# A change to a kernel

A Trainium2 kernel in Tile. Each change is traced through the code before it is run; then its result is given, and at the end why.

## The inputs

From the reference program:

~~~python
kernel_name = 'mk_decoder_preln_d2_seqx_r8_95ce6c'
~~~

The reference program's inputs, by name, type and shape:

~~~text
x: float32 [64, 128, 128]
ctx_512: float32 [64, 77, 64]
L0_attn_Wqkv: float32 [128, 384]
L0_attn_bqkv: float32 [384]
L0_attn_Wout: float32 [128, 128]
L0_attn_bout: float32 [128]
L0_attn_omega: float32 [2, 16, 8, 32]
L0_attn_quad_nodes: float32 [2]
L0_attn_quad_weights: float32 [2]
L0_xattn_Wq: float32 [128, 1024]
L0_xattn_Wk: float32 [64, 1024]
L0_xattn_Wv: float32 [64, 1024]
L0_xattn_Wo: float32 [1024, 128]
L0_xattn_bo: float32 [128]
L0_ffn_wqkv: float32 [2, 128, 1536]
L0_ffn_q_scale: float32 [2, 64]
L0_ffn_k_scale: float32 [2, 64]
L0_ffn_wo: float32 [2, 512, 128]
L0_ffn_ln_g: float32 [2, 128]
L0_ffn_ln_b: float32 [2, 128]
L0_ffn_w1: float32 [2, 128, 682]
L0_ffn_b1: float32 [2, 682]
L0_ffn_w2: float32 [2, 341, 128]
L0_ffn_b2: float32 [2, 128]
L1_attn_norm_weight: float32 [128]
L1_attn_fwd_W_in: float32 [772, 128]
L1_attn_fwd_conv_w: float32 [512, 4]
L1_attn_fwd_conv_b: float32 [512]
L1_attn_fwd_dt_bias: float32 [4]
L1_attn_fwd_A_log: float32 [4]
L1_attn_fwd_D: float32 [4]
L1_attn_fwd_norm_w: float32 [256]
L1_attn_fwd_W_out: float32 [128, 256]
L1_attn_bwd_W_in: float32 [772, 128]
L1_attn_bwd_conv_w: float32 [512, 4]
L1_attn_bwd_conv_b: float32 [512]
L1_attn_bwd_dt_bias: float32 [4]
L1_attn_bwd_A_log: float32 [4]
L1_attn_bwd_D: float32 [4]
L1_attn_bwd_norm_w: float32 [256]
L1_attn_bwd_W_out: float32 [128, 256]
L1_attn_proj_W: float32 [128, 256]
L1_attn_proj_b: float32 [128]
L1_xattn_Wq: float32 [128, 128]
L1_xattn_bq: float32 [128]
L1_xattn_Wk: float32 [64, 128]
L1_xattn_bk: float32 [128]
L1_xattn_Wv: float32 [64, 128]
L1_xattn_bv: float32 [128]
L1_xattn_Wo: float32 [128, 128]
L1_xattn_bo: float32 [128]
L1_ffn_W1: float32 [16, 128, 64]
L1_ffn_b1: float32 [16, 64]
L1_ffn_W2: float32 [16, 64, 128]
L1_ffn_b2: float32 [16, 128]
L1_ffn_Wr: float32 [128, 16]
L1_ffn_br: float32 [16]
~~~

## The kernel

This version passes the check below. Parts that the changes do not touch are left out, as marked.

~~~python
import math
from contextlib import ExitStack
import numpy as np
import concourse.bass as bass
import concourse.tile as tile
from concourse import mybir
F32 = mybir.dt.float32
BF16 = mybir.dt.bfloat16
F32R = mybir.dt.float32r
AF = mybir.ActivationFunctionType
ALU = mybir.AluOpType
AX = mybir.AxisListType
PSUM = bass.MemoryType.PSUM
P = 128
NBATCH = 64
T = 128
CK = 77
CB = 4
W = CB * T
LOG_SET = "natural_log_exp_and_others"
SILU_SET = "silu_and_others"
NOSYNC = mybir.DependencyInfo(mybir.DependencyClass.NoSync, mybir.DependencyReason.DATA)
BIG = 2.0 ** 100
W1, W2, W3 = (2, 2, 1)
R1, R2, R3, R4, UB = (3, 1, 1, 1, 2)
Q1, Q2, Q3 = (3, 2, 2)
U5, VB = (9, 3)
TG = ((0, 0), (0, 1), (0, 2), (0, 3))
PT = ((0, 2), (1, 2), (1, 3))
P1 = 11
AH = (2, 2, 3, 2, 4)
LB, XB, YB, ZD, PH, CO = (3, 3, 4, 3, 5, 7)
SO, OF = (12, 0)
E1, E2, E3 = (2, 4, 0)
RB, Y1, Y2 = (5, 4, 1)
FB = 3
LAG = 2
D1, D2, D3, D4 = (3, 1, 3, 1)
SIDES = ("left", "right")
def layout(inputs):
# ... lines 41 to 45 left out
    nb = ctx.shape[0]
# ... lines 47 to 56 left out
    om = np.zeros((4, 8, 8, 2, 2, 32), z)
    for h in range(16):
        om[h % 4, :, h // 2, h % 2] = f["L0_attn_omega"][:, h].transpose(1, 0, 2)
    d["a_om"] = np.tile(om.reshape(32, 8, P), (4, 1, 1))
    d["a_s"] = f["L0_attn_quad_nodes"].reshape(1, 2)
    d["a_sp"] = np.tile(np.repeat(f["L0_attn_quad_nodes"], 32), 2).reshape(P, 1)
    d["a_wp"] = np.tile(np.repeat(f["L0_attn_quad_weights"], 32), 2).reshape(P, 1)
# ... lines 64 to 133 left out
    d["k_eye4"] = np.tile(eye, (1, 4))
    d["k_ends"] = np.stack([i != 0, i != P - 1], 1).astype(z)
    d["k_bsel"] = np.tile(np.eye(32, dtype=z), (3, 1))
# ... lines 137 to 144 left out
    d["k_idx"] = (16.0 - np.arange(16)).astype(z).reshape(1, 16)
    half = np.arange(0, 64, 2, dtype=np.float32)
    inv = 1.0 / 10000.0 ** (half / 64)
    tt = np.arange(P, dtype=np.float32)
    fr = (tt[:, None] * inv[None]).astype(np.float32)
    base = (half + 0.4 * 64) / (1.4 * 64)
    sc = base[None] ** (((tt - 64) / 32.0)[:, None])
    cos, sin = np.cos(fr), np.sin(fr)
    tab = np.zeros((P, 2, 2, 2, 32), np.float64)
    for j, (s, g) in enumerate(((sc, 8.0), (1.0 / sc, 1.0))):
        tab[:, 0, j, 0] = cos * s * g
        tab[:, 0, j, 1] = cos * s * g
        tab[:, 1, j, 0] = -sin * s * g
        tab[:, 1, j, 1] = sin * s * g
    d["k_rot"] = tab.astype(z)
    return {k: np.ascontiguousarray(v) for k, v in d.items()}
class Steps:
    def __init__(self):
        self.jobs = []
    def add(self, start, gen):
        self.jobs.append((start, len(self.jobs), gen))
    def run(self):
        jobs = sorted(self.jobs, key=lambda j: j[:2])
        live, step, k = [], 0, 0
        while live or k < len(jobs):
            while k < len(jobs) and jobs[k][0] <= step:
                live.append(jobs[k][2])
                k += 1
            nxt = []
            for g in live:
                try:
                    next(g)
                    nxt.append(g)
                except StopIteration:
                    pass
            live = nxt
            step += 1
def build(tc, a, out, nb=NBATCH, blocks="123456"):
    nc = tc.nc
    act = nc.scalar.activation
    V, G = nc.vector, nc.gpsimd
    ctr = [0]
    cur = {}
    def nm(s):
        ctr[0] += 1
        return f"{s}_{ctr[0]}"
    def t(shape, tag, dt=F32, bufs=None):
        return cur["wk"].tile(list(shape), dt, tag=tag, name=nm(tag), bufs=bufs)
    def ps(tag, dt=F32):
        n, banks = cur["ps_n"][tag]
        shape = [P, 512] if banks == 1 else [P, banks, 512]
        if dt == BF16:
            shape = [P, 1024]
        return cur["ps"].tile(shape, dt, tag=tag, name=nm(tag), bufs=n)
    def mm(o, l, r, start=True, stop=True, **k):
        return nc.tensor.matmul(o, lhsT=l, rhs=r, start=start, stop=stop, **k)
    def mm3(o, l, r, start=True, stop=True):
        mm(o, l[0], r[0], start, False)
        mm(o, l[0], r[1], False, False)
        mm(o, l[1], r[0], False, stop)
    def tr(o, i, ident):
        return nc.tensor.transpose(o, i, ident)
    def wt(shape, name, dt=F32):
        return cur["w"].tile(list(shape), dt, tag=name, name=name)
    def load(name, eng=None):
        ap = a[name]
        x = wt(ap.shape, name)
        (eng or nc.sync).dma_start(x, ap)
        return x
    def brow(name, shape):
        x = wt([P] + list(shape), name)
        nc.sync.dma_start(x, a[name].to_broadcast([P] + list(shape)))
        return x
    def cast(x, name, dt, shape=None):
        y = wt(shape or x.shape, name, dt)
        V.tensor_copy(y, x)
        return y
    def wsplit(parts, shape, name):
        hi, lo = wt(shape, name + "h", F32R), wt(shape, name + "l", F32R)
        for x, ix in parts:
            V.tensor_copy(hi[ix], x)
            V.tensor_tensor(lo[ix], x, hi[ix], ALU.subtract)
        return hi, lo
    def pair(x, name):
        n = x.shape[1]
        y = wt([P, 2 * n], name, F32R)
        V.tensor_copy(y[:, :n], x)
        V.tensor_tensor(y[:, n:], x, y[:, :n], ALU.subtract)
        return y
    def mmpair(o, l, w):
        n = w.shape[1] // 2
        mm(o, l[0], w, stop=False)
        mm(o[:, :n], l[1], w[:, :n], start=False)
    def stage(ap):
        x = t(ap.shape, "stage", bufs=1)
        nc.sync.dma_start(x, ap)
        return x
    def split(x, shape, tag, bufs=None, eng=None):
        hi, lo = t(shape, tag + "h", F32R, bufs), t(shape, tag + "l", F32R, bufs)
        nc.scalar.copy(hi, x)
        V.tensor_tensor(lo, x, hi, ALU.subtract)
        return hi, lo
    def rsqrt(o, i, bias):
        act(o, i, AF.Ln, bias=bias)
        act(o, o, AF.Exp, scale=-0.5)
    late = tc.keep_in_program_order
    def after(ins, prev):
        for p in prev:
            tc.add_manual_dep(ins.ins, p.ins.name, NOSYNC, reason="table sets")
        return ins
    def back_to_log():
        with tc.high_priority():
            tc.keep_in_program_order(nc.scalar.preload_act_table_set(LOG_SET))
    st = ExitStack()
    pp = st.enter_context(tc.tile_pool(name="pp", bufs=1))
    cur["w"] = pp
    nc.scalar.preload_act_table_set(LOG_SET)
    xt = pp.tile([P, nb, P], F32, tag="xt", name="xt")
    xin = a["x"].rearrange("b t d -> t b d")
    xout = out.rearrange("b t d -> t b d")
    for c in range(0, nb, CB):
        nc.sync.dma_start(xt[:, c:c + CB], xin[:, c:c + CB])
    eye = load("k_eye")
    eps5, tiny = wt([P, 1], "eps5"), wt([P, 1], "tiny")
    V.memset(eps5, 1e-5)
    V.memset(tiny, 1e-37)
    eyeb = cast(eye, "eyeb", BF16)
    def ln_stats(src):
        s6, mv, r = t([P, CB, 6], "ln6"), t([P, CB, 2], "lnmv"), t([P, CB], "lnr")
        for b in range(CB):
            V.bn_stats(s6[:, b], src[b])
            V.bn_aggr(mv[:, b], s6[:, b])
        rsqrt(r, mv[:, :, 1], eps5)
        return mv, r
# ... lines 279 to 290 left out
    def xs(c):
        return [xt[:, c + b] for b in range(CB)]
    def add_bias(c, row):
        v = xt[:, c:c + CB]
        G.tensor_tensor(v, v, row.unsqueeze(1).to_broadcast([P, CB, P]), ALU.add)
    def add_out(c, p):
        v = xt[:, c:c + CB].rearrange("p b d -> p (b d)")
        V.tensor_tensor(v, p, v, ALU.add)
    chunks = list(range(0, nb, CB))
    class Block:
        ahead = 0
        def __init__(s):
            s.d, s.first = {}, None
        def begin(s, pool):
            s.first = s.pro(chunks[0])
            for _ in range(s.ahead):
                keep, cur["wk"] = cur["wk"], pool
                next(s.first)
                cur["wk"] = keep
                yield
        def start(s, c):
            return s.first if s.first and c == chunks[0] else s.pro(c)
    class Ahead:
        def __init__(s, pool):
            s.pool = pool
        def tile(s, shape, dt, tag, name, bufs):
            return s.pool.tile(shape, dt, tag="ahead_" + tag, name=name, bufs=1)
    class B1(Block):
        psum = {"fp": (2, 1), "s": (3, 1), "u": (1, 1), "a": (2, 1)}
        def load(s):
            s.w, s.bqk, s.om = load("a_w"), load("a_b"), load("a_om")
            s.sp, s.wp, s.wo, s.tri, s.blk = (load(n) for n in ("a_sp", "a_wp", "a_wo", "k_tri", "k_blk"))
            s.bv, s.bo, s.sr = brow("a_bv", [P]), brow("a_bo", [P]), brow("a_s", [2])
        def setup(s):
            s.w2 = wsplit([(s.w[:, 0:256], slice(None))], [P, 256], "aw")
            s.blk = cast(s.blk, "ablk", F32R)
            s2, rs = wt([P, 2], "s2"), wt([P, 2], "rs2")
            V.tensor_scalar(s2, s.sr, 0.0, 2.0, ALU.max, ALU.mult)
            rsqrt(rs, s2, tiny)
            V.tensor_tensor(s2, s2, rs, ALU.mult)
            v = s.om.rearrange("p g (h r m) -> p (g h) r m", h=2, r=2)
            V.tensor_tensor(v, v, s2.unsqueeze(1).unsqueeze(3).to_broadcast([P, 16, 2, 32]), ALU.mult)
            s.omx = wt([P, 8, P], "omx", F32R)
            V.tensor_copy(s.omx, s.om)
            V.tensor_tensor(s.omx[64:], s.om[64:], s.omx[64:], ALU.subtract)
            cw, sq, s.fb, s.lo, s.hi = (wt([P, 1], n) for n in ("cw", "sqc", "fb", "flo", "fhi"))
            V.tensor_scalar(cw, s.wp, 0.0, 1.0 / 32.0, ALU.max, ALU.mult)
            act(s.fb, cw, AF.Ln, bias=tiny)
            act(sq, s.fb, AF.Exp, scale=-0.5)
            V.tensor_tensor(sq, sq, cw, ALU.mult)
            V.scalar_tensor_tensor(s.fb, s.fb, 0.5, s.sp, ALU.mult, ALU.subtract)
            V.tensor_scalar(s.lo, sq, math.exp(-20.0), None, ALU.mult)
            V.tensor_scalar(s.hi, sq, math.exp(20.0), None, ALU.mult)
            s.va = []
            for i in range(3):
                x = wt([P, CB, 16, 32], f"va{i}")
                G.memset(x, 0.0)
                G.memset(x[:, :, :, 8:9], 1.0)
                s.va.append(x)
        def pro(s, c):
# ... lines 351 to 394 left out
            for k in range(4):
                x, r = t([P, 2, W], "qx", F32R, 6), slice(32 * k, 32 * k + 32)
                for u, v in enumerate((hi, lo, hi, lo)):
                    nc.sync.dma_start(x[32 * u:32 * u + 32].bitcast(F32), v[r].bitcast(F32))
                d["qx"].append(x)
            d["o"] = t([P, CB, 16, 8], "otok")
        def unit(s, c, g):
            d = s.d[c]
            f = t([P, 2, W], "feat", bufs=FB)
            for j in (1, 0):
                fp = ps("fp")
                mm(fp, s.omx[:, g], d["qx"][g // 2][:, j])
                act(f[:, j], fp, AF.Exp, bias=s.fb)
            V.tensor_scalar(f, f, s.lo, s.hi, ALU.max, ALU.min)
            for _ in range(W1):
                yield
            am, sc = t([P, 2, CB, T], "am", bufs=3), [ps("s"), ps("s")]
            for b in range(CB):
                bs = slice(b * T, (b + 1) * T)
                for hh in range(2):
                    r = slice(64 * hh, 64 * hh + 64)
                    mm(sc[hh][:, bs], f[r, 1, bs], f[r, 0, bs])
            for hh in range(2):
                V.tensor_tensor(am[:, hh], sc[hh].rearrange("p (k t) -> p k t", k=CB),
                                s.tri.unsqueeze(1).to_broadcast([P, CB, T]), ALU.mult)
            for _ in range(W2):
                yield
            if g % 2 == 0:
                d["u"] = ps("u")
            u = d["u"]
            for b in range(CB):
                for hh in range(2):
# ... lines 427 to 456 left out
        def emit(s, S, hook):
            for i, c in enumerate(chunks):
                S.add(8 * i, s.start(c))
                for g in range(8):
                    S.add(8 * i + P1 + g, s.unit(c, g))
            S.add(8 * max(len(chunks) - 2, 0) + 9, hook)
    def softmax8(sc, scale, n):
        m, d = t([P, 2, 4], "mx", bufs=4), t([P, 8], "dn", bufs=4)
        p = t([P, 8, n], "prob", bufs=3)
# ... lines 466 to 476 left out
    def normalise(p, d, n):
        V.tensor_reduce(d, p, AX.X, ALU.add)
        V.reciprocal(d, d)
        G.tensor_tensor(p, p, d.unsqueeze(2).to_broadcast([P, 8, n]), ALU.mult)
# ... lines 481 to 488 left out
    class B2(Block):
        psum = {"B": (5, 1), "a": (3, 1)}
        ahead = AH[0]
        def load(s):
            s.bo = brow("c_bo", [P])
        def setup(s):
            A, B = t([P, 8, P], "qx", bufs=6), t([P, 8, P], "qx", bufs=6)
            def part(name, q):
                ap = a[name][:, 8 * q:8 * q + 8]
                x = t(ap.shape, "am", bufs=3)
                nc.sync.dma_start(x, ap)
                return x
            for q in range(2):
                wq, wk = part("c_wqT", q), part("c_wkT", q)
                p1 = ps("a")
                for h in range(8):
                    mm(p1[:, h * 64:(h + 1) * 64], wq[:, h], wk[:, h])
                nc.scalar.copy(A[:, 4 * q:4 * q + 4], p1.rearrange("p (g m) -> p g m", g=4))
                wv, wo = part("c_wvT", q), part("c_wo", q)
                p2 = ps("a")
                for h in range(8):
                    mm(p2[64 * (h % 2):64 * (h % 2) + 64, (h // 2) * P:(h // 2 + 1) * P], wv[:, h], wo[:, h])
                nc.scalar.copy(B[:, 4 * q:4 * q + 4], p2.rearrange("p (g m) -> p g m", g=4))
            s.A = wsplit([(A, slice(None))], A.shape, "cAs")
            s.B = wsplit([(B, slice(None))], B.shape, "cBs")
# ... lines 514 to 533 left out
            sc = [ps("B"), ps("B")]
# ... lines 535 to 569 left out
        def emit(s, S, hook):
            for i, c in enumerate(chunks):
                S.add(8 * i, s.start(c))
                for k in range(8):
                    S.add(8 * i + 8 + k, s.unit(c, k // 2, k % 2))
            S.add(8 * max(len(chunks) - 2, 0) + 9, hook)
    class B3(Block):
        psum = {"B": (5, 1), "a": (3, 1)}
        ahead = AH[1]
        def load(s):
            s.wo, s.w2 = load("f_wo"), load("f_w2")
            s.lg, s.lb, s.b1, s.b2 = (load(n) for n in ("f_lg", "f_lb", "f_b1", "f_b2"))
        def setup(s):
            s.rot = wt([P, 2, 2, 2, 64], "rot")
            krot, qsr = stage(a["k_rot"]), t([P, 2, 2, 64], "stage2", bufs=1)
            nc.sync.dma_start(qsr, a["f_qs"].to_broadcast([P, 2, 2, 64]))
            for l in range(2):
                for j in range(2):
                    V.tensor_tensor(s.rot[:, l, 0, j], krot[:, 0, j].rearrange("p a d -> p (a d)"),
                                    qsr[:, l, j], ALU.mult)
                    for u in range(2):
                        V.tensor_tensor(s.rot[:, l, 1, j, 32 * u:32 * u + 32], krot[:, 1, j, u],
                                        qsr[:, l, j, 32 - 32 * u:64 - 32 * u], ALU.mult)
            s.band = cast(stage(a["k_band"]), "band", BF16)
            parts = []
            for l in range(2):
                w1 = t([P, 6, P], "stage1")
                nc.sync.dma_start(w1, a["f_w1"][:, l])
                p1 = ps("a")
                for g in range(6):
                    mm(p1[:, g:g + 1], w1[:, g], s.lb[:, l:l + 1])
                V.tensor_tensor(s.b1[:, l], p1[:, 0:6], s.b1[:, l], ALU.add)
                V.tensor_scalar(w1, w1, s.lg[:, l:l + 1], None, ALU.mult)
                parts.append((w1, (slice(None), l)))
            s.w1 = wsplit(parts, [P, 2, 6, P], "w1s")
            s.wqkv = wsplit(((stage(a["f_wqkv"][:, l]), (slice(None), l)) for l in range(2)), [P, 2, 1536], "wqs")
        def halves(s, y):
            return [y[0:64, :, 0:T], y[64:128, :, 1:T + 1]]
# ... lines 608 to 627 left out
        def unit(s, c, l, b):
            d = s.d[c]
            hs = [x[:, b] for x in d["hs"]]
            qk, v = [ps("B"), ps("B")], ps("a")
# ... lines 632 to 650 left out
            G.tensor_tensor(t1, t1, t2, ALU.add)
            act(n2, n2, AF.Ln, bias=tiny)
            act(n2, n2, AF.Exp, scale=-0.5)
            V.tensor_scalar(n2, n2, 1e12, None, ALU.min)
            tv = t1.rearrange("p j h d -> p (j h) d")
            G.tensor_tensor(tv, tv, n2.unsqueeze(2).to_broadcast([P, 16, 64]), ALU.mult)
            for _ in range(D1):
                yield
            qkT = t([P, 2, 4, T], "qkT", bufs=1)
            for j in range(2):
                tp = ps("B")
                for g in range(4):
                    tr(tp[:, g * T:(g + 1) * T], t1[:, j, 2 * g:2 * g + 2].rearrange("p h d -> p (h d)"), eye)
                nc.scalar.copy(qkT[:, j].rearrange("p g t -> p (g t)"), tp)
            for _ in range(D2):
                yield
            sc = [ps("B"), ps("B")]
            for i in range(2):
                mm(sc[i], eyeb, s.band.unsqueeze(1).to_broadcast([P, 4, P]), stop=False)
            for g in range(4):
                for i in range(2):
                    r = slice(64 * i, 64 * i + 64)
                    mm(sc[i][:, g * T:(g + 1) * T], qkT[r, 0, g], qkT[r, 1, g], start=False, stop=g == 3)
            p, dn = softmax8(sc, 1.0, T)
            normalise(p, dn, T)
            for _ in range(D3):
                yield
            pt = transp8(p, T, "B")
            for _ in range(D4):
                yield
            u = ps("a")
            for g in range(4):
                for i in range(2):
# ... lines 684 to 690 left out
        def ffn(s, c, l):
# ... lines 692 to 707 left out
            hs = split(to_feat(h), [P, W], "fT", 1)
            yield
            gl = ag = t([P, 3, W], "gl", bufs=1)
            for g in range(3):
                pg = ps("a")
                mm3(pg, [x[:, l, 3 + g] for x in s.w1], hs)
                act(gl[:, g], pg, AF.Identity, bias=s.b1[:, l, 3 + g:4 + g])
                if g == 1:
                    yield
            tc.keep_in_program_order(act(gl, gl, AF.Gelu))
            back_to_log()
            for g in range(3):
                pg = ps("a")
                mm3(pg, [x[:, l, g] for x in s.w1], hs)
                V.scalar_tensor_tensor(ag[:, g], pg, s.b1[:, l, g:g + 1], gl[:, g], ALU.add, ALU.mult)
                if g == 0:
                    yield
            yield
            w = ps("a")
            for g in range(3):
# ... lines 728 to 761 left out
    class B4(Block):
        psum = {"c": (3, 1), "a": (1, 1), "x": (1, 1), "g": (1, 1), "y": (2, 1)}
        ahead = AH[2]
        def load(s):
            s.nw, s.wdt, s.cw, s.cb, s.dd, s.gw = (
                load(n) for n in ("m_nw", "m_wdt", "m_cw", "m_cb", "m_d", "m_gw"))
            s.dtb, s.al, s.pb = brow("m_dtb", [8]), brow("m_al", [8]), brow("m_pb", [P])
            s.eye4, s.ends, s.bself = load("k_eye4"), load("k_ends"), load("k_bsel")
        def setup(s):
            act(s.al, s.al, AF.Exp)
            V.tensor_scalar(s.al, s.al, -1.0, None, ALU.mult)
            s.bsel = cast(s.bself, "bselb", BF16)
            s.F = wt([P, 2, 2, P], "mF")
            x = t([P, 8, P], "probT", bufs=2)
            wo, pw = x[:, 0:4].rearrange("p (d j) m -> p d j m", d=2), x[:, 4:6]
            nc.sync.dma_start(wo, a["m_wout"])
            nc.sync.dma_start(pw, a["m_pw"])
            for d in range(2):
                for j in range(2):
                    p1 = ps("a")
                    mm(p1[:, :P], wo[:, d, j], pw[:, d])
                    V.tensor_scalar(s.F[:, d, j], p1[:, :P], s.gw[:, d, j:j + 1], None, ALU.mult)
            V.tensor_scalar(s.wdt, s.wdt, s.nw, None, ALU.mult)
            s.win, s.wf = {}, {}
            for d in range(2):
                x = t([P, 8, P], "probT", bufs=2)
                nc.sync.dma_start(x[:, 0:6], a["m_win"][:, d])
                V.tensor_scalar(x[:, 0:6], x[:, 0:6], s.nw, None, ALU.mult)
                full = [g for g in range(4) if (d, g) in PT]
                part = [k for k in range(6) if k - 2 not in full]
                w = wsplit([(x[:, k], (slice(None), i)) for i, k in enumerate(part)], [P, len(part), P], f"win{d}")
                for i, k in enumerate(part):
                    s.win[d, k] = [y[:, i] for y in w]
                for g in full:
                    r = t([P, 8, P], "probT", bufs=2)[:, 0:4]
                    nc.sync.dma_start(r, a["m_cwr"][d:d + 1, g].to_broadcast([P, 4, P]))
                    V.tensor_tensor(r, r, x[:, g + 2:g + 3].to_broadcast([P, 4, P]), ALU.mult)
                    s.wf[d, g] = wsplit([(r, slice(None))], [P, 4, P], f"wf{d}{g}")
            s.wdt = pair(s.wdt, "wdts")
            s.one = wt([P, 1], "one")
            V.memset(s.one, 1.0 / 256)
            s.zero = wt([P, CB + 1, 4], "zero")
            V.memset(s.zero, 0.0)
            s.logs, s.silus, s.ready, s.count = [], [], [], 0
        def log(s, *a, **k):
            if s.count:
                s.logs.append(lambda: act(*a, **k))
            else:
                s.silus.append(act(*a, **k))
        def wait(s):
            n = s.count
            while s.count == n > 0:
                yield
        def cluster(s):
            done = s.silus
            if s.count:
                with tc.high_priority():
                    ld = after(nc.scalar.preload_act_table_set(LOG_SET), s.silus)
                done = [after(f(), [ld]) for f in s.logs]
            with tc.high_priority():
                if s.count < s.total - 1:
                    s.ready = [after(nc.scalar.preload_act_table_set(SILU_SET), done)]
            s.logs, s.silus = [], []
            s.count += 1
            yield
        def silu(s, o, i, **k):
            s.silus.append(after(act(o, i, AF.Silu, **k), s.ready))
        def pro(s, c):
            D = s.d[c] = {}
            s6, mv, vr = t([P, CB, 6], "ln6"), t([P, CB, 2], "lnmv", bufs=3), t([P, 2, CB], "lnvr", bufs=3)
            for b in range(CB):
                V.bn_stats(s6[:, b], xt[:, c + b])
                V.bn_aggr(mv[:, b], s6[:, b])
            V.tensor_scalar(vr[:, 0], mv[:, :, 1], 1e-5, None, ALU.add)
            V.tensor_scalar(vr[:, 1], vr[:, 0], 1e-5, None, ALU.mult)
            V.tensor_tensor(vr[:, 1], vr[:, 1], mv[:, :, 1], ALU.add)
            s.log(vr, vr, AF.Ln)
            s.log(vr, vr, AF.Exp, scale=-0.5)
            yield from s.wait()
            yield
# ... lines 842 to 902 left out
        def conv(s, c, d, g):
            D = s.d[c]
# ... lines 905 to 940 left out
        def ssd(s, c, d, b):
            D = s.d[c]
# ... lines 943 to 948 left out
            L = t([P, 4 * T], "L", bufs=LB)
# ... lines 950 to 1002 left out
            for b in range(CB):
                V.scalar_tensor_tensor(xt[:, c + b], o[:, b * P:(b + 1) * P], rr[:, b:b + 1], xt[:, c + b],
                                       ALU.mult, ALU.add)
        def emit(s, S, hook):
            n, m = len(chunks), OF if s.first else OF + s.ahead
            for i, c in enumerate(chunks):
                S.add(8 * max(i - 2, 0) + (m if i > 2 else 0), s.start(c))
                for k in range(8):
                    S.add(8 * i + CO + k + m, s.conv(c, k // 4, k % 4))
                    S.add(8 * i + SO + k + m, s.ssd(c, k // 4, k % 4))
            s.total = n + (SO + 10 + E1 + E2) // 8 + 1
            for i in range(s.total):
                S.add(8 * i + PH + m, s.cluster())
            S.add(8 * (n - 1) + 10 + m, hook)
    class B5(Block):
        psum = {"s": (3, 1), "p": (2, 1), "u": (1, 1), "a": (2, 1)}
        ahead = AH[3]
        def load(s):
            s.wq, s.bq, s.wk, s.bk, s.wv, s.wo, s.sel4, s.quad = (
                load(n) for n in ("i_wq", "i_bq", "i_wk", "i_bk", "i_wv", "i_wo", "k_sel4", "k_quad"))
            s.bv, s.bo = brow("i_bv", [P]), brow("i_bo", [P])
        def setup(s):
            s.bq4 = wt([P, 4], "bq4")
            V.tensor_scalar(s.bq4, s.quad, s.bq, None, ALU.mult)
            s.vi = []
            for i in range(VB):
                x = wt([CK, CB, 16, 32], f"vi{i}")
                G.memset(x, 0.0)
                s.vi.append(x)
        def pro(s, c):
            d = s.d[c] = {}
# ... lines 1034 to 1094 left out
        def emit(s, S, hook):
            for i, c in enumerate(chunks):
                S.add(8 * i, s.start(c))
                for k in range(8):
                    S.add(8 * i + U5 + k, s.unit(c, k // 2, k % 2))
            S.add(8 * max(len(chunks) - 2, 0) + 9, hook)
    class B6(Block):
        psum = {"p": (4, 1), "o": (2, 1), "a": (2, 1)}
        ahead = AH[4]
        def load(s):
            s.b2f, s.wr, s.b1f = load("e_b2"), load("e_wr"), load("e_b1")
            s.br, s.idx = brow("e_br", [16]), brow("k_idx", [16])
        def pieces(s, x, shape, name):
            r = []
            for i in range(3):
# ... lines 1110 to 1114 left out
            return r
        def setup(s):
            s.sel = cast(stage(a["k_esel"]), "eselb", BF16)
            s.w1 = wsplit([(stage(a["e_w1"]), slice(None))], [P, 8, P], "ew1s")
            s.w2 = wsplit([(stage(a["e_w2"]), slice(None))], [P, 8, P], "ew2s")
            s.wr = pair(s.wr, "ewrs")
            one, s.mone, s.sb2 = wt([16, 1], "eone"), wt([P, 1], "emone"), wt([P, 1], "esb2")
            V.memset(one, 1.0)
            V.memset(s.mone, -1.0)
            p1 = ps("a")
            mm(p1[:, 0:1], s.b2f, one)
            V.tensor_copy(s.sb2, p1[:, 0:1])
            V.tensor_scalar(s.b1f, s.b1f, -1.0, None, ALU.mult)
            for i, x in enumerate(s.pieces(s.b1f, [1, 8, P], "eb1p")):
                nc.sync.dma_start(s.sel[64 + i:65 + i], x)
            s.b2 = wt([P, P], "eb2x", BF16)
            G.memset(s.b2, 0.0)
            for i, x in enumerate(s.pieces(s.b2f, [16, P], "eb2p")):
                nc.sync.dma_start(s.b2[16 * i:16 * i + 16], x)
            s.gt = []
            for i in range(3):
                x = wt([P, CB, P], f"egt{i}")
                G.memset(x, 0.0)
                s.gt.append(x)
        def pro(s, c):
# ... lines 1140 to 1155 left out
            for k in range(2):
# ... lines 1157 to 1160 left out
                V.tensor_reduce(m2, cd, AX.X, ALU.max)
                V.tensor_tensor(o, cd, m2.unsqueeze(2).to_broadcast(S3), ALU.is_ge)
                oh.append(o)
                if k == 0:
                    curl = t(S3, "e_l2")
# ... lines 1166 to 1169 left out
            yield
            yield
            gp = to_feat(gt)
            d["gn"] = t([P, W], "gn", BF16)
            act(d["gn"], gp, AF.Identity, bias=s.mone)
        def unit(s, c, g):
            d = s.d[c]
            p1 = ps("p")
            mm3(p1, [w[:, g] for w in s.w1], d["h"], stop=False)
            mm(p1, s.sel[:, g], d["gn"], start=False)
            hi, lo = t([P, W], "erh", F32R, RB), t([P, W], "erl", F32R, RB)
            act(hi, p1, AF.Relu)
            V.scalar_tensor_tensor(lo, p1, 0.0, hi, ALU.max, ALU.subtract)
            for _ in range(Y1):
                yield
            if g == 0:
                d["o"] = ps("o")
                mm(d["o"], s.b2, d["gn"], stop=False)
            mm3(d["o"], [w[:, g] for w in s.w2], (hi, lo), start=False, stop=g == 7)
            if g < 7:
                return
            y = t([P, W], "eo")
            act(y, d["o"], AF.Identity, bias=s.sb2)
            for _ in range(Y2):
                yield
            add_out(c, to_feat(y.rearrange("p (b t) -> p b t", b=CB)))
            nc.sync.dma_start(xout[:, c:c + CB], xt[:, c:c + CB])
        def emit(s, S, hook):
            for i, c in enumerate(chunks):
                S.add(8 * i, s.start(c))
                for g in range(8):
                    S.add(8 * i + 8 + g, s.unit(c, g))
            S.add(8 * max(len(chunks) - 2, 0) + 9, hook)
    seq = [k() for i, k in enumerate((B1, B2, B3, B4, B5, B6)) if str(i + 1) in blocks]
    wpools = {}
    def open_w(i):
        wpools[i] = tc.tile_pool(name=f"w{i}", bufs=1, side=SIDES[i % 2])
        cur["w"] = wpools[i].__enter__()
        seq[i].load()
    def setup_later(i):
        yield
        if i < len(seq):
            keep = cur["w"]
            cur["w"] = wt_pool[i]
            seq[i].setup()
            cur["w"] = keep
            yield
            yield from seq[i].begin(Ahead(wt_pool[i]))
    wt_pool = {}
    open_w(0)
    wt_pool[0] = cur["w"]
    with tc.tile_pool(name="ps0", bufs=1, space=PSUM) as p0, tc.tile_pool(name="wk_", bufs=2, side=SIDES[1]) as wk0:
        cur["wk"] = wk0
        cur["ps"], cur["ps_n"] = p0, {"a": (2, 1)}
        seq[0].setup()
    for i, blk in enumerate(seq):
        if i + 1 < len(seq):
            open_w(i + 1)
            wt_pool[i + 1] = cur["w"]
        with tc.tile_pool(name=f"wk{i}", bufs=2, side=SIDES[(i + 1) % 2]) as wk, \
                tc.tile_pool(name=f"ps{i + 1}", bufs=1, space=PSUM) as pq:
            cur["wk"], cur["ps"], cur["ps_n"] = wk, pq, blk.psum
            S = Steps()
            blk.emit(S, setup_later(i + 1))
            S.run()
        wpools[i].__exit__(None, None, None)
    if "6" not in blocks:
        nc.sync.dma_start(xout, xt)
    st.close()
def kernel(**inputs):
    import concourse.bacc as bacc
    from concourse.bass_utils import run_bass_kernel_spmd
    d = layout(inputs)
    nc = bacc.Bacc("TRN2", target_bir_lowering=False, num_devices=1)
    aps = {n: nc.dram_tensor(n, v.shape, mybir.dt.from_np(v.dtype), kind="ExternalInput").ap() for n, v in d.items()}
    out = nc.dram_tensor("out", (NBATCH, T, P), F32, kind="ExternalOutput").ap()
    with tile.TileContext(nc) as tc:
        build(tc, aps, out)
    r = run_bass_kernel_spmd(nc, [d], core_ids=[0])
    return r.results[0]["out"]
~~~

## The check

Each version is built for the chip and then run in the instruction-level simulator with its race detector on. The run must end, and the outputs must be finite and agree with the reference within bounds. A version can fail by a data race, a semaphore race, a deadlock, NaN or inf, wrong values, a read of memory that it has not written, or a refusal by the build. The simulator fills memory that was never written with NaN and refuses most reads of bytes that still belong to an earlier tile. Tile gives a tile its slot at its first write; tiles of one tag take their slots in the order in which the code first writes them, while other ready work may be reordered; a deadlock over slots is found when the kernel is built.

## Change 1, to the kernel above

~~~diff
--- before.py
+++ after.py
@@ -19,7 +19,7 @@
 W = CB * T
 LOG_SET = "natural_log_exp_and_others"
 SILU_SET = "silu_and_others"
-NOSYNC = mybir.DependencyInfo(mybir.DependencyClass.NoSync, mybir.DependencyReason.DATA)
+GELU_SET = "gelu_and_others"
 BIG = 2.0 ** 100
 W1, W2, W3 = (2, 2, 1)
 R1, R2, R3, R4, UB = (3, 1, 1, 1, 2)
@@ -158,6 +158,330 @@
         tab[:, 1, j, 1] = sin * s * g
     d["k_rot"] = tab.astype(z)
     return {k: np.ascontiguousarray(v) for k, v in d.items()}
+ENGINES = ("PE", "DVE", "ACT", "POOL", "SP", "ACTQ")
+SETS = {AF.Exp: LOG_SET, AF.Ln: LOG_SET, AF.Silu: SILU_SET, AF.Gelu: GELU_SET}
+SYNC = 35.0
+SWITCH = 200.0
+STICK = 3000.0
+GROUP = 900.0
+def box(ap):
+    dims = list(ap.ap)
+    row = dims[0][0]
+    if len(dims) == 1 or row == 0:
+        return ap.tensor.name, 0, 1 << 30, 0, 1 << 30
+    p0, f0 = divmod(ap.offset, row)
+    lo = hi = f0
+    for st, n in dims[1:]:
+        if st < 0:
+            lo += st * (n - 1)
+        else:
+            hi += st * (n - 1)
+    return ap.tensor.name, p0, p0 + dims[0][1], lo, hi + 1
+def cols(ap):
+    return math.prod(n for _, n in list(ap.ap)[1:])
+def in_psum(ap):
+    return ap.space == PSUM
+def is_ap(x):
+    return hasattr(x, "ap") and hasattr(x, "offset")
+class Op:
+    def __init__(s, eng, name):
+        s.eng, s.name, s.calls = eng, name, []
+        s.reads, s.writes, s.deps = [], [], set()
+        s.occ = s.lat = 0.0
+        s.part = s.set = s.key = None
+        s.dual = False
+        s.out, s.tiles = [], []
+class Queue:
+    def __init__(s, rec, eng, real):
+        s.rec, s.eng, s.real = rec, eng, real
+    def __getattr__(s, name):
+        f = getattr(s.real, name)
+        return lambda *a, **k: s.rec.add(s.eng, name, f, a, k)
+class Recorder:
+    def __init__(s, tc):
+        s.tc, nc = tc, tc.nc
+        s.tensor, s.vector = Queue(s, "PE", nc.tensor), Queue(s, "DVE", nc.vector)
+        s.scalar, s.gpsimd = Queue(s, "ACT", nc.scalar), Queue(s, "POOL", nc.gpsimd)
+        s.sync = Queue(s, "SP", nc.sync)
+        s.ops, s.tiles, s.slots, s.last = [], {}, {}, None
+        s.set, s.held = None, set()
+        s.joined = False
+        s.time = 0.0
+        s.log = []
+    def alloc(s, pool, shape, dt, tag, name, bufs, default):
+        x = pool.tile(list(shape), dt, tag=tag, name=name, bufs=bufs)
+        n = bufs or default
+        slot = s.slots.setdefault((id(pool), tag), [n, [], []])
+        slot[2].append(x.tensor.name)
+        s.tiles[x.tensor.name] = [slot, [], [], []]
+        return x
+    def join(s, on):
+        s.joined = on
+        s.last = None
+    def cut(s):
+        s.last = None
+    def cost(s, o, eng, name, a, k):
+        if eng == "PE":
+            out, l = a[0], k["lhsT"] if name == "matmul" else a[1]
+            n, big = cols(out), l.dtype in (F32, F32R)
+            if name == "transpose":
+                c = max(0.85 * n * (1 if big else 0.5), 56.0)
+            elif l.dtype == F32:
+                c = 2 * max(0.838 * n, 0.84 * cols(l))
+            elif l.dtype == F32R:
+                c = max(0.457 * n, 0.84 * cols(l))
+            else:
+                c = max(0.422 * n, 0.44 * cols(l))
+            up = lambda v: 32 if v <= 32 else 64 if v <= 64 else 128
+            part = up(list(l.ap)[0][1]), up(cols(l))
+            pos = (box(l)[1] if part[0] < 128 else 0), (box(out)[1] if part[1] < 128 else 0)
+            return c, 165.0, part, pos
+        out = a[0]
+        n = max([cols(out)] + [cols(x) for x in a[1:] if is_ap(x)])
+        psum = any(is_ap(x) and in_psum(x) for x in list(a) + list(k.values()))
+        aps = sum(is_ap(x) and cols(x) == 1 and cols(out) > 1 for x in list(a[2:]) + list(k.values()))
+        if eng == "ACT":
+            c = (37 if psum else 88) + 0.838 * n + 98 * aps
+            return c, 125.0, None, None
+        if eng == "DVE":
+            o.dual = not psum
+            sb = sum(is_ap(x) for x in a[1:])
+            if name == "bn_stats":
+                o.dual, c = False, 177
+            elif name == "bn_aggr":
+                o.dual, c = False, 81
+            elif name == "reciprocal":
+                o.dual, c = False, 62 + 6.2 * n
+            elif name == "tensor_reduce":
+                o.dual, c = False, 62 + 1.042 * n
+            elif name == "tensor_tensor_scan":
+                c = 65 + 2.083 * n
+            elif name in ("tensor_scalar", "tensor_copy") and not psum:
+                c = 66 + 0.52 * n + 60 * aps
+            elif name == "memset":
+                o.dual, c = False, 32 + 0.5 * n
+            else:
+                c = 64 + 1.043 * n + 30 * aps
+            return c, 84.0, None, None
+        if eng == "POOL":
+            if name == "memset":
+                return 30 + 0.85 * n, 70.0, None, None
+            bc = any(is_ap(x) and list(x.ap)[-1][0] == 0 for x in a[1:])
+            return 60 + (1.8 if bc else 2.27) * n, 48.0, None, None
+        nbytes = 4 * cols(out) * list(out.ap)[0][1]
+        return (450.0 if eng == "SP" else 60.0), 2000.0 + nbytes / 150.0, None, None
+    def add(s, eng, name, f, a, k):
+        k = {x: y for x, y in k.items()}
+        if eng in ("ACT", "POOL") and name == "dma_start":
+            e2 = "ACT" if eng == "ACT" else "POOL"
+            o = s.new(e2, name, f, a, k)
+            o.occ, o.lat = 60.0, 2500.0
+            return o
+        return s.new(eng, name, f, a, k)
+    def new(s, eng, name, f, a, k):
+        o = Op(eng, name)
+        dma = name == "dma_start"
+        c, extra, part, pos = s.cost(o, "SP" if dma else eng, name, a, k)
+        w = [a[0]] + [v for x, v in k.items() if x == "accum_out"]
+        r = [x for x in list(a[1:]) + [v for x, v in k.items() if x != "accum_out"] if is_ap(x)]
+        if eng == "PE" and name == "matmul" and not k.get("start", True):
+            r.append(a[0])
+        if eng == "ACT" and name == "activation":
+            o.set = SETS.get(a[2])
+        o.part = part
+        if eng == "PE":
+            dt = k["lhsT"].dtype if name == "matmul" else a[1].dtype
+            key = a[0].tensor.name, part
+            p = s.last
+            more = c
+            if p is not None and pos not in p.run:
+                more = max(0.0, c - max(p.run.values())) + 7.0
+            if p is not None and p.part == part and (s.joined or (p.key == key and p.occ + more <= GROUP)):
+                o = p
+                if pos in o.run:
+                    o.run = {}
+                o.run[pos] = c
+                o.occ += more
+            else:
+                o.run, o.occ = {pos: c}, c
+            o.key = key
+        else:
+            o.occ = c
+        o.lat = o.occ + extra
+        if o.calls == []:
+            s.ops.append(o)
+        o.calls.append((f, a, k))
+        o.reads += [box(x) for x in r]
+        o.writes += [box(x) for x in w]
+        s.last = o if eng == "PE" else None
+        return o
+    def edges(s):
+        hit = lambda x, y: x[1] < y[2] and y[1] < x[2] and x[3] < y[4] and y[3] < x[4]
+        for i, o in enumerate(s.ops):
+            o.idx = i
+        known = {}
+        for o in s.ops:
+            for b in o.reads:
+                t = s.tiles.get(b[0])
+                if t is None:
+                    continue
+                for p, c in t[1]:
+                    if hit(b, c):
+                        o.deps.add(p)
+            for b in o.writes:
+                t = s.tiles.get(b[0])
+                if t is None:
+                    continue
+                for p, c in t[1] + t[2]:
+                    if hit(b, c):
+                        o.deps.add(p)
+            for b in o.writes:
+                t = s.tiles.get(b[0])
+                if t is not None:
+                    t[3].append(o)
+                    inside = lambda c: b[1] <= c[1] and c[2] <= b[2] and b[3] <= c[3] and c[4] <= b[4]
+                    t[1] = [x for x in t[1] if x[0] is o or not inside(x[1])] + [(o, b)]
+                    t[2] = [x for x in t[2] if x[0] is o or not inside(x[1])]
+            for b in o.reads:
+                t = s.tiles.get(b[0])
+                if t is not None:
+                    t[2].append((o, b))
+                    t[3].append(o)
+            o.deps.discard(o)
+        for name, t in s.tiles.items():
+            users = set(t[3])
+            for o in users:
+                o.tiles.append(name)
+            t[4:] = [len(users), 0.0]
+        for slot in s.slots.values():
+            slot[3:] = [[x for x in slot[2] if s.tiles[x][4]]]
+    def order(s):
+        s.edges()
+        ops = s.ops
+        left, ready = {}, {}
+        live = set(map(id, ops))
+        for o in ops:
+            o.deps = {p for p in o.deps if id(p) in live}
+            for p in o.deps:
+                p.out.append(o)
+            left[o.idx] = len(o.deps)
+            ready[o.idx] = s.time
+        scale = 1.0
+        tot = max(sum(o.occ for o in ops if o.eng == e) for e in ENGINES)
+        scale = tot / max(len(ops), 1)
+        cand = {e: [] for e in ENGINES}
+        for o in ops:
+            if not left[o.idx]:
+                cand[o.eng].append(o)
+        free = {e: s.time for e in ENGINES}
+        part, aset, pool_end = None, s.set, s.time
+        done, start = [], {}
+        held, place = s.held, {}
+        def room(o):
+            t, need = 0.0, {}
+            for x in o.tiles:
+                if x not in held:
+                    slot = s.tiles[x][0]
+                    need[id(slot)] = need.get(id(slot), 0) + 1
+                    if len(slot[1]) + slot[3].index(x) + 1 > slot[0]:
+                        return None
+                    if len(place.get(id(slot), ())) >= slot[0]:
+                        t = max(t, sorted(place[id(slot)])[need[id(slot)] - 1])
+            return t
+        while len(done) < len(ops):
+            best = None
+            assert any(cand.values()), "a cycle"
+            for e in ENGINES:
+                c, st, f = [], [], free[e]
+                for o in cand[e]:
+                    r = room(o)
+                    if r is not None:
+                        c.append(o)
+                        st.append(max(f, r, ready[o.idx], pool_end if o.dual else 0.0))
+                if not c:
+                    continue
+                t0 = min(st)
+                pick = None
+                for o, t in zip(c, st):
+                    if t > t0 + 1e-6:
+                        continue
+                    k = o.idx * scale
+                    if e == "PE" and o.part != part:
+                        k += STICK
+                    if e == "ACT" and o.set and o.set != aset:
+                        k += 2 * STICK
+                    if pick is None or k < pick[0]:
+                        pick = k, o
+                if best is None or t0 < best[0]:
+                    best = t0, e, pick[1]
+            if not best:
+                sch = set(map(id, done))
+                for o in ops:
+                    if id(o) not in sch and any(x.startswith("t1_24") or x.startswith("B_42") for x in o.tiles):
+                        print("left", o.eng, o.idx, o.name, o.tiles, [(p.idx, p.eng, p.name, p.tiles) for p in o.deps if id(p) not in sch])
+                for e in ENGINES:
+                    for o in cand[e]:
+                        print("stuck", e, o.idx, o.name, o.writes[:1], [x for x in o.tiles if x not in held])
+                for (_, tag), slot in s.slots.items():
+                    if len(slot[1]) >= slot[0] and len(slot[1]) and any(s.tiles[x][4] for x in slot[1]):
+                        print("full", tag, slot[0], [(x, s.tiles[x][4]) for x in slot[1]])
+            assert best, "no place for any tile"
+            t, e, o = best
+            cand[e].remove(o)
+            extra = 0.0
+            if e == "PE":
+                if o.part != part:
+                    extra = SWITCH
+                part = o.part
+            if e == "ACT" and o.set:
+                if o.set != aset:
+                    extra = 1290.0
+                aset = o.set
+            free[e] = t + extra + o.occ
+            end = t + extra + o.lat
+            if e == "POOL":
+                pool_end = end
+            start[o.idx] = t
+            for x in o.tiles:
+                tl = s.tiles[x]
+                slot = tl[0]
+                if x not in held:
+                    held.add(x)
+                    slot[1].append(x)
+                    slot[2].remove(x)
+                    slot[3].remove(x)
+                    pl = place.setdefault(id(slot), [])
+                    if len(pl) >= slot[0]:
+                        pl.remove(min(pl))
+                tl[4] -= 1
+                tl[5] = max(tl[5], end)
+                if not tl[4] and x in slot[1]:
+                    slot[1].remove(x)
+                    place[id(slot)].append(tl[5])
+            done.append(o)
+            for q in o.out:
+                ready[q.idx] = max(ready[q.idx], end + (SYNC if q.eng != e else 0.0))
+                left[q.idx] -= 1
+                if not left[q.idx]:
+                    cand[q.eng].append(q)
+        s.sim = [(start[o.idx], o) for o in done]
+        s.time = max(free.values())
+        return done
+    def flush(s):
+        E = mybir.EngineType
+        done = s.order()
+        with s.tc.manual_schedule(engines={E.PE, E.DVE, E.Activation, E.Pool, E.SP}):
+            for o in done:
+                if o.set and o.set != s.set:
+                    s.tc.nc.scalar.preload_act_table_set(o.set)
+                    s.set = o.set
+                for f, a, k in o.calls:
+                    f(*a, **k)
+        s.log.append((s.time, {e: sum(o.occ for o in done if o.eng == e) for e in ENGINES}))
+        s.ops, s.last = [], None
+        for t in s.tiles.values():
+            t[1:] = [[], [], []]
+            t[0][1].clear()
 class Steps:
     def __init__(self):
         self.jobs = []
@@ -180,7 +504,8 @@
             live = nxt
             step += 1
 def build(tc, a, out, nb=NBATCH, blocks="123456"):
-    nc = tc.nc
+    nc = Recorder(tc)
+    build.rec = nc
     act = nc.scalar.activation
     V, G = nc.vector, nc.gpsimd
     ctr = [0]
@@ -189,13 +514,15 @@
         ctr[0] += 1
         return f"{s}_{ctr[0]}"
     def t(shape, tag, dt=F32, bufs=None):
-        return cur["wk"].tile(list(shape), dt, tag=tag, name=nm(tag), bufs=bufs)
+        if isinstance(cur["wk"], Ahead):
+            return nc.alloc(cur["wk"].pool, shape, dt, "ahead_" + tag, nm(tag), 1, 1)
+        return nc.alloc(cur["wk"], shape, dt, tag, nm(tag), bufs, 2)
     def ps(tag, dt=F32):
         n, banks = cur["ps_n"][tag]
         shape = [P, 512] if banks == 1 else [P, banks, 512]
         if dt == BF16:
             shape = [P, 1024]
-        return cur["ps"].tile(shape, dt, tag=tag, name=nm(tag), bufs=n)
+        return nc.alloc(cur["ps"], shape, dt, tag, nm(tag), n, n)
     def mm(o, l, r, start=True, stop=True, **k):
         return nc.tensor.matmul(o, lhsT=l, rhs=r, start=start, stop=stop, **k)
     def mm3(o, l, r, start=True, stop=True):
@@ -205,15 +532,15 @@
     def tr(o, i, ident):
         return nc.tensor.transpose(o, i, ident)
     def wt(shape, name, dt=F32):
-        return cur["w"].tile(list(shape), dt, tag=name, name=name)
+        return nc.alloc(cur["w"], shape, dt, name, name, None, 1)
     def load(name, eng=None):
         ap = a[name]
         x = wt(ap.shape, name)
         (eng or nc.sync).dma_start(x, ap)
         return x
-    def brow(name, shape):
+    def brow(name, shape, eng=None):
         x = wt([P] + list(shape), name)
-        nc.sync.dma_start(x, a[name].to_broadcast([P] + list(shape)))
+        (eng or nc.sync).dma_start(x, a[name].to_broadcast([P] + list(shape)))
         return x
     def cast(x, name, dt, shape=None):
         y = wt(shape or x.shape, name, dt)
@@ -247,23 +574,17 @@
     def rsqrt(o, i, bias):
         act(o, i, AF.Ln, bias=bias)
         act(o, o, AF.Exp, scale=-0.5)
-    late = tc.keep_in_program_order
     def after(ins, prev):
-        for p in prev:
-            tc.add_manual_dep(ins.ins, p.ins.name, NOSYNC, reason="table sets")
+        ins.deps.update(prev)
         return ins
-    def back_to_log():
-        with tc.high_priority():
-            tc.keep_in_program_order(nc.scalar.preload_act_table_set(LOG_SET))
     st = ExitStack()
     pp = st.enter_context(tc.tile_pool(name="pp", bufs=1))
     cur["w"] = pp
-    nc.scalar.preload_act_table_set(LOG_SET)
-    xt = pp.tile([P, nb, P], F32, tag="xt", name="xt")
+    xt = wt([P, nb, P], "xt")
     xin = a["x"].rearrange("b t d -> t b d")
     xout = out.rearrange("b t d -> t b d")
-    for c in range(0, nb, CB):
-        nc.sync.dma_start(xt[:, c:c + CB], xin[:, c:c + CB])
+    first = CB if blocks[0] == "1" else nb
+    nc.sync.dma_start(xt[:, 0:first], xin[:, 0:first])
     eye = load("k_eye")
     eps5, tiny = wt([P, 1], "eps5"), wt([P, 1], "tiny")
     V.memset(eps5, 1e-5)
@@ -313,14 +634,16 @@
     class Ahead:
         def __init__(s, pool):
             s.pool = pool
-        def tile(s, shape, dt, tag, name, bufs):
-            return s.pool.tile(shape, dt, tag="ahead_" + tag, name=name, bufs=1)
     class B1(Block):
         psum = {"fp": (2, 1), "s": (3, 1), "u": (1, 1), "a": (2, 1)}
         def load(s):
-            s.w, s.bqk, s.om = load("a_w"), load("a_b"), load("a_om")
-            s.sp, s.wp, s.wo, s.tri, s.blk = (load(n) for n in ("a_sp", "a_wp", "a_wo", "k_tri", "k_blk"))
-            s.bv, s.bo, s.sr = brow("a_bv", [P]), brow("a_bo", [P]), brow("a_s", [2])
+            q = nc.scalar
+            s.sr, s.om = brow("a_s", [2], q), load("a_om", q)
+            s.wp, s.sp = load("a_wp", q), load("a_sp", q)
+            s.w, s.bqk, s.blk = load("a_w"), load("a_b"), load("k_blk")
+            s.bv, s.bo, s.tri, s.wo = brow("a_bv", [P]), brow("a_bo", [P]), load("k_tri"), load("a_wo")
+            for c in range(CB, nb, CB):
+                nc.sync.dma_start(xt[:, c:c + CB], xin[:, c:c + CB])
         def setup(s):
             s.w2 = wsplit([(s.w[:, 0:256], slice(None))], [P, 256], "aw")
             s.blk = cast(s.blk, "ablk", F32R)
@@ -409,11 +732,13 @@
             for _ in range(W1):
                 yield
             am, sc = t([P, 2, CB, T], "am", bufs=3), [ps("s"), ps("s")]
+            nc.join(True)
             for b in range(CB):
                 bs = slice(b * T, (b + 1) * T)
                 for hh in range(2):
                     r = slice(64 * hh, 64 * hh + 64)
                     mm(sc[hh][:, bs], f[r, 1, bs], f[r, 0, bs])
+            nc.join(False)
             for hh in range(2):
                 V.tensor_tensor(am[:, hh], sc[hh].rearrange("p (k t) -> p k t", k=CB),
                                 s.tri.unsqueeze(1).to_broadcast([P, CB, T]), ALU.mult)
@@ -667,10 +992,12 @@
             sc = [ps("B"), ps("B")]
             for i in range(2):
                 mm(sc[i], eyeb, s.band.unsqueeze(1).to_broadcast([P, 4, P]), stop=False)
+            nc.join(True)
             for g in range(4):
                 for i in range(2):
                     r = slice(64 * i, 64 * i + 64)
                     mm(sc[i][:, g * T:(g + 1) * T], qkT[r, 0, g], qkT[r, 1, g], start=False, stop=g == 3)
+            nc.join(False)
             p, dn = softmax8(sc, 1.0, T)
             normalise(p, dn, T)
             for _ in range(D3):
@@ -714,8 +1041,7 @@
                 act(gl[:, g], pg, AF.Identity, bias=s.b1[:, l, 3 + g:4 + g])
                 if g == 1:
                     yield
-            tc.keep_in_program_order(act(gl, gl, AF.Gelu))
-            back_to_log()
+            act(gl, gl, AF.Gelu)
             for g in range(3):
                 pg = ps("a")
                 mm3(pg, [x[:, l, g] for x in s.w1], hs)
@@ -813,14 +1139,7 @@
             while s.count == n > 0:
                 yield
         def cluster(s):
-            done = s.silus
-            if s.count:
-                with tc.high_priority():
-                    ld = after(nc.scalar.preload_act_table_set(LOG_SET), s.silus)
-                done = [after(f(), [ld]) for f in s.logs]
-            with tc.high_priority():
-                if s.count < s.total - 1:
-                    s.ready = [after(nc.scalar.preload_act_table_set(SILU_SET), done)]
+            s.ready = [after(f(), s.silus) for f in s.logs] if s.count else s.silus
             s.logs, s.silus = [], []
             s.count += 1
             yield
@@ -1010,8 +1329,7 @@
                 for k in range(8):
                     S.add(8 * i + CO + k + m, s.conv(c, k // 4, k % 4))
                     S.add(8 * i + SO + k + m, s.ssd(c, k // 4, k % 4))
-            s.total = n + (SO + 10 + E1 + E2) // 8 + 1
-            for i in range(s.total):
+            for i in range(n + (SO + 10 + E1 + E2) // 8 + 1):
                 S.add(8 * i + PH + m, s.cluster())
             S.add(8 * (n - 1) + 10 + m, hook)
     class B5(Block):
@@ -1176,6 +1494,7 @@
             d = s.d[c]
             p1 = ps("p")
             mm3(p1, [w[:, g] for w in s.w1], d["h"], stop=False)
+            nc.cut()
             mm(p1, s.sel[:, g], d["gn"], start=False)
             hi, lo = t([P, W], "erh", F32R, RB), t([P, W], "erl", F32R, RB)
             act(hi, p1, AF.Relu)
@@ -1218,10 +1537,6 @@
     wt_pool = {}
     open_w(0)
     wt_pool[0] = cur["w"]
-    with tc.tile_pool(name="ps0", bufs=1, space=PSUM) as p0, tc.tile_pool(name="wk_", bufs=2, side=SIDES[1]) as wk0:
-        cur["wk"] = wk0
-        cur["ps"], cur["ps_n"] = p0, {"a": (2, 1)}
-        seq[0].setup()
     for i, blk in enumerate(seq):
         if i + 1 < len(seq):
             open_w(i + 1)
@@ -1229,12 +1544,18 @@
         with tc.tile_pool(name=f"wk{i}", bufs=2, side=SIDES[(i + 1) % 2]) as wk, \
                 tc.tile_pool(name=f"ps{i + 1}", bufs=1, space=PSUM) as pq:
             cur["wk"], cur["ps"], cur["ps_n"] = wk, pq, blk.psum
+            if i == 0:
+                cur["w"] = wt_pool[0]
+                blk.setup()
+                cur["w"] = wt_pool[min(1, len(seq) - 1)]
             S = Steps()
             blk.emit(S, setup_later(i + 1))
             S.run()
+            nc.flush()
         wpools[i].__exit__(None, None, None)
     if "6" not in blocks:
         nc.sync.dma_start(xout, xt)
+        nc.flush()
     st.close()
 def kernel(**inputs):
     import concourse.bacc as bacc
~~~

### Trace

1. The diff in order.
- `NOSYNC` goes and `GELU_SET` arrives.
- New `box`, `cols`, `Op`, `Queue` and `Recorder` hold back every engine call, compute dependences, choose an order, and emit it in `flush` under `manual_schedule`.
- `build` uses `nc = Recorder(tc)`. `t`, `ps` and `wt` allocate through `nc.alloc`.
- `late` and `back_to_log` go, and `after` now edits `ins.deps`.
- `xt` is loaded as its first 4 batches, and the rest in `B1.load`. Some B1 loads move to the ACT queue.
- `join(True)` surrounds the score matmuls of B1 and B3. The `Gelu` call loses its manual table calls.
- `cluster` in B4 records dependences instead of preloads, and `s.total` goes.
- B6 gets `nc.cut()`. The `ps0` and `wk_` pools go, and `setup` of block 0 runs inside `wk0`/`ps1`. `flush()` follows each block.

2. Input loads. With blocks "123456", `first` is CB = 4, so `xt[:, 0:4]` is written at once. `open_w(0)` calls `B1.load` once, and `for c in range(CB, nb, CB)` writes 4..7, then 32..35 in the middle, and 60..63 last. All 64 batches are written. For another first block, `first = nb` covers everything. These loads precede every recorded reader, and `xt` comes from `wt`, so it has an entry in `s.tiles`. Closed by `nc.alloc(cur["w"], shape, dt, name, name, None, 1)`.

3. ACT-queue loads. `brow("a_s", [2], q)` and `load("a_om", q)` give `nc.scalar.dma_start`. The `Queue` wrapper passes "ACT", `add` makes an ACT op, and the real call is `nc.scalar.dma_start`. These are plain fp32 copies without cast or accumulation; the Trainium skill (DMA: Bandwidth & Descriptors) places plain copies on SP/ACT. Legal.

4. Setup of B1 in the new place. Does it need the lost pools? Its printed lines use `wt`, `wsplit` and `cast`, none of which calls `t` or `ps`. `cur["w"] = wt_pool[0]` is set first, so its weights land in w0, and the pool is then restored to `wt_pool[1]`. Closed.

5. Dependences. A reader takes `for p, c in t[1]: if hit(b, c)`. A writer takes `t[1] + t[2]`, so RAW, WAR and WAW are all covered. Is pruning with a bounding box unsafe for a strided write? Suppose writer q has a box with holes and covers earlier writer p in a hole. Then `hit` is also true, so q depends on p, and a later reader reaches p through q. Transitive order survives. For the visible `bitcast(F32)` of F32R data the element size does not change, so boxes keep one unit. The line `accum_out` is counted as a write.

6. Merged PE ops. A merge needs `s.last`, and every non-PE call sets it to None, so only contiguous matmuls merge. Could a merge make a cycle? All dependences of the later member point to ops recorded earlier than the merged one, or to itself, which `discard(o)` removes. With `join(True)` in B1 the eight matmuls write two "s" tiles. `room` asks for both at once and the tag has 3 slots. B3 takes two of 5 "B" slots. Closed.

7. PSUM bits. The Trainium skill (PSUM) says `first_mm` clears the bits of the whole bank over the written quadrants. Can the sorter place a start between two accumulating matmuls of another column group in that bank? In B3 the band matmul starts all 512 columns. Each `start=False` matmul adds `a[0]` to its reads and so follows it. In B6 `mm(d["o"], s.b2, d["gn"], stop=False)` starts the bank, and later `mm3(..., start=False)` calls overlap it in full, so they chain. `cut()` only ends a merge; the `s.sel` matmul still reads `p1`. In B2 setup each head is one complete matmul in `p1` and one in `p2`. In `ffn` each `pg` is one full-bank group. In `mmpair` the second matmul overlaps the first, which orders those two but not a start on other columns of the bank.

8. The same question stays for the column-wise `start` groups in `ssd`. The scheduler has no edge between disjoint columns of one bank, and a merge can break at `GROUP = 900`. Those matmuls are left out, so no failure can be derived there. It is the open hazard.

9. Slots. `alloc` appends in call order, and `room` returns None when `len(slot[1]) + slot[3].index(x) + 1 > slot[0]`. First trip with "s", n = 3: tiles 1 and 2 give 0+1 and 0+2, both allowed. The next pair needs 2+1 = 3 for its first, allowed, and 4 for its second, refused until one retires. The tile retires when `tl[4]` users are all emitted. Emission is thus a linear order in which each reused slot's former users come first, so engine queues cannot wait in a ring.

10. Can the sorter itself get stuck? A tight place is B4 setup during B3: "probT" has 2 slots, a unit's transposed probabilities may hold one, and `x` the other. `r` waits for the unit's later matmuls. These do not depend on `r`, so they are picked and the slot frees. Last setup trip, d = 1: x stays, r for g = 2 retires after its `wsplit`, then g = 3 takes the place. In B3 setup the single "stage" slot passes from k_rot to k_band to two halves of f_wqkv, each fully read before the next in code order; the generator expression keeps that order. Closed on visible lines.

11. Blocks and flushes. After a flush the lists are cleared but `held` stays. A weight loaded in block i and used in i+1 is in `held`, so it asks for no slot. Cross-flush dependences are dropped by `id(p) in live`, while emission order keeps the older ops first and Tile adds the semaphores. The slot key is `id(pool)`: could a dead pool's id return with another n? Whether the context keeps its pools alive is not printed; it remains a minor doubt.

12. Tables. `flush` inserts a preload when `o.set != s.set`, in emitted ACT order. The first Ln or Exp therefore loads LOG_SET, since `s.set` begins as None. `act(gl, gl, AF.Gelu)` loads GELU_SET, and the next Exp reloads LOG_SET. Copy, Identity and Relu have no entry; the Trainium skill (ScalarE: Activation LUTs) says cheap functions are in every set. No wrong table follows.

13. B4 `cluster`. At count 0 the log calls were issued at once and are in `s.silus`, so `s.ready` is that list. At count 1 each `f()` records Ln then Exp, dependent on older Silu ops. New Silu ops depend on them. Middle and last clusters are the same; with empty logs `s.ready` is `[]`. All edges point backwards. `wait` releases readers only after `count` moves, so they are recorded after the deferred log ops. Cluster count stays `n + (SO + 10 + E1 + E2) // 8 + 1`, 16 + 28//8 + 1 = 20, as before. `total` has no remaining printed reader.

14. Leftovers. The debug prints run only when `best` is empty. `s.log` of the Recorder is a list and nothing calls it as an engine. The final output DMA in B6 is recorded after `add_out` writes the same `xt` box and is flushed in the last loop trip.

15. Weighing. No printed line leads to a certain fault. The riskiest new access is the reordered PE accumulation in shared PSUM banks. In the visible cases of step 7, `mmpair` apart, it is closed by full-bank starts or complete matmuls; in the left-out ones it could give wrong values. Next comes an assert over slots. The forecast is a pass.

Verdict before the run: it passes the check (chance of passing: 70 in 100).

### Result

The version passed the check. It also gave the right result on a Trainium2 chip.

## Why change 1 passed

A near version deadlocked:

~~~text
DeadlockException: Deadlock detected!
Tile t1_3305_13622 (needed by I-17099, InstTensorTensor from kernel.py::427) is waiting for a slot of tag 't1' of pool 'wk2' (bufs=2); all of that tag's slots are held by t1_3284_13601, t1_3294_13611.
Tile B_3314_13631 (needed by I-17125, InstMatmult from kernel.py::427) is waiting for a slot of tag 'B' of pool 'ps3' (bufs=5); all of that tag's slots are held by B_3299_13616, B_3300_13617, B_3307_13624, B_3308_13625, B_3328_13645.
If the tiles on a line above must be live at the same time, raise bufs= for their tag or give some of them another tag.
  line 1512, in kernel: with tile.TileContext(nc) as tc:
~~~

From that version to this one (the hunks that bear on the fault; 5 others are left out):

~~~diff
--- before.py
+++ after.py
@@ -212,7 +212,7 @@
         x = pool.tile(list(shape), dt, tag=tag, name=name, bufs=bufs)
         n = bufs or default
-        slot = s.slots.setdefault((id(pool), tag), [])
-        slot.append(x.tensor.name)
-        s.tiles[x.tensor.name] = [slot[-1 - n] if len(slot) > n else None, [], []]
+        slot = s.slots.setdefault((id(pool), tag), [n, [], []])
+        slot[2].append(x.tensor.name)
+        s.tiles[x.tensor.name] = [slot, [], [], []]
         return x
     def join(s, on):
@@ -330,8 +333,4 @@
                 if t is None:
                     continue
-                if t[0] is not None:
-                    old = s.tiles.get(t[0])
-                    if old is not None:
-                        o.deps.update(p for p, _ in old[1] + old[2])
                 for p, c in t[1] + t[2]:
                     if hit(b, c):
@@ -340,4 +339,5 @@
                 t = s.tiles.get(b[0])
                 if t is not None:
+                    t[3].append(o)
                     inside = lambda c: b[1] <= c[1] and c[2] <= b[2] and b[3] <= c[3] and c[4] <= b[4]
                     t[1] = [x for x in t[1] if x[0] is o or not inside(x[1])] + [(o, b)]
@@ -347,5 +347,13 @@
                 if t is not None:
                     t[2].append((o, b))
+                    t[3].append(o)
             o.deps.discard(o)
+        for name, t in s.tiles.items():
+            users = set(t[3])
+            for o in users:
+                o.tiles.append(name)
+            t[4:] = [len(users), 0.0]
+        for slot in s.slots.values():
+            slot[3:] = [[x for x in slot[2] if s.tiles[x][4]]]
     def order(s):
         s.edges()
@@ -369,12 +377,28 @@
         part, aset, pool_end = None, s.set, s.time
         done, start = [], {}
+        held, place = s.held, {}
+        def room(o):
+            t, need = 0.0, {}
+            for x in o.tiles:
+                if x not in held:
+                    slot = s.tiles[x][0]
+                    need[id(slot)] = need.get(id(slot), 0) + 1
+                    if len(slot[1]) + slot[3].index(x) + 1 > slot[0]:
+                        return None
+                    if len(place.get(id(slot), ())) >= slot[0]:
+                        t = max(t, sorted(place[id(slot)])[need[id(slot)] - 1])
+            return t
         while len(done) < len(ops):
             best = None
+            assert any(cand.values()), "a cycle"
             for e in ENGINES:
-                c = cand[e]
+                c, st, f = [], [], free[e]
+                for o in cand[e]:
+                    r = room(o)
+                    if r is not None:
+                        c.append(o)
+                        st.append(max(f, r, ready[o.idx], pool_end if o.dual else 0.0))
                 if not c:
                     continue
-                f = free[e]
-                st = [(max(f, ready[o.idx], pool_end if o.dual else 0.0)) for o in c]
                 t0 = min(st)
                 pick = None
@@ -407,4 +443,20 @@
                 pool_end = end
             start[o.idx] = t
+            for x in o.tiles:
+                tl = s.tiles[x]
+                slot = tl[0]
+                if x not in held:
+                    held.add(x)
+                    slot[1].append(x)
+                    slot[2].remove(x)
+                    slot[3].remove(x)
+                    pl = place.setdefault(id(slot), [])
+                    if len(pl) >= slot[0]:
+                        pl.remove(min(pl))
+                tl[4] -= 1
+                tl[5] = max(tl[5], end)
+                if not tl[4] and x in slot[1]:
+                    slot[1].remove(x)
+                    place[id(slot)].append(tl[5])
             done.append(o)
             for q in o.out:
~~~

The change could most easily have broken in the order of tile placement. Ops are now re-sorted and emitted under `manual_schedule`, so the sorter must respect how many slots each tag has. `room` does this with `if len(slot[1]) + slot[3].index(x) + 1 > slot[0]: return None`. It counts the live tiles, reserves a place for every earlier unplaced tile of the tag, and frees a place only when `tl[4]`, counted over all users, reaches 0.

The near version had only an edge to the tile n back (`slot[-1 - n]`), made from `old[1] + old[2]`. That covers accesses recorded up to the new tile's write. Readers recorded later, after a `yield`, got no edge, and nothing reserved places for earlier tiles. Its message shows both symptoms. `t1_3305_13622` waits behind two `t1` tiles still held. `B_3314_13631` waits while the later `B_3328_13645` holds one of the five `B` slots. Likely the late readers are the transposes of `t1` after the `D1` yields in the unit of B3, which need `B` slots themselves. The message does not name them. That a tile gets its slot at its first write comes from the stated check, and that it waits while all slots of its tag are held comes from the message; the hold until the last user and the reservation come from the code.

The trace in hindsight. The forecast was right. Step 9 decided it: it quoted the `room` test and the retirement through `tl[4]`. It left unsaid that `slot[3].index(x)` reserves places for earlier tiles, and step 15 ranked PSUM accumulation above slots, whereas the near run failed over slots. No step that bears on the verdict is false; step 13 is loose where it says that each `f()` records Ln then Exp, since each deferred `f()` records one `act` call, and the Ln and the Exp are two of them. Step 8 rested on left-out column groups and step 10 partly guessed at who holds `probT`. The pass, in simulator and on the chip, settles for this schedule the PSUM order doubt of step 8, the `id(pool)` doubt of step 11 and the assert over slots.

To carry over. When a change re-sorts recorded ops before Tile sees them, check that its slot model counts every user of a tile, those recorded after the next tile's write included, and reserves places for earlier tiles of the same tag.
